# Router logits of the FFN layer: the product computed with experts on partitions and turned back, with the last LayerNorm transposes moved ahead of it

A Trainium2 kernel in raw Bass, reviewed for correctness before it was run.

## The reference

~~~python
import numpy as np
import jax
import jax.numpy as jnp
def _softmax(x, axis=-1):
    return jax.nn.softmax(x, axis=axis)
def _gelu(x):
    return jax.nn.gelu(x, approximate=True)
def _silu(x):
    return jax.nn.silu(x)
def _sigmoid(x):
    return jax.nn.sigmoid(x)
def _layernorm(x, axis=-1, eps=1e-05):
    m = jnp.mean(x, axis=axis, keepdims=True)
    v = jnp.var(x, axis=axis, keepdims=True)
    return (x - m) / jnp.sqrt(v + eps)
def _scatter_add(tgt, idx, src, axis=0):
    return tgt.at[idx].add(src)
def _segment_sum(src, seg, n):
    return jax.ops.segment_sum(src, seg, n)
kernel_name = 'mk_gnn_ffn_d1_gnn_r8_cb85c2'
def setup_inputs(seed: int=0):
    np.random.seed(seed)
    _w = jnp.asarray
    def _rec_inputs():
        import jax
        import jax.numpy as jnp
        _gk = jax.random.key(seed)
        x = -0.0005963 + 1.001 * jax.random.normal(jax.random.fold_in(_gk, 1), (384, 1024), jnp.float32)
        src = jax.random.randint(jax.random.fold_in(_gk, 2), (6144,), 0, 384, jnp.int32)
        dst = jax.random.randint(jax.random.fold_in(_gk, 3), (6144,), 0, 384, jnp.int32)
        _o = jnp.argsort(dst, stable=True)
        src = src[_o]
        dst = dst[_o]
        edge_type_5 = jax.random.randint(jax.random.fold_in(_gk, 12), (6144,), 0, 5, jnp.int32)
        return (x, src, dst, edge_type_5)
    x, src, dst, edge_type_5 = _rec_inputs()
    def _L0_gnn_setup():
        import jax, jax.numpy as jnp
        import numpy as np
        N = 384
        E = 12288
        IN_F = 1024
        OUT_F = 1024
        H = 16
        D = OUT_F // H
        NUM_ETYPES = 4
        def _build_mask(edge_index, edge_type, edge_type_weights, dtype):
            src, dst = (edge_index[0], edge_index[1])
            w = jax.nn.softplus(edge_type_weights)
            mask = jnp.full((N, N), -jnp.inf, dtype=dtype)
            mask = mask.at[src, dst].set(w[edge_type - 1])
            diag = jnp.diagonal(mask)
            idx = jnp.arange(N)
            mask = mask.at[idx, idx].set(jnp.where(jnp.isneginf(diag), w[3], diag))
            return mask
        key = jax.random.key(seed)
        ks = jax.random.split(key, 20)
        p = lambda k, shape: jax.random.normal(k, shape, dtype=jnp.float32) * 0.02
        return {'x': jax.random.normal(ks[0], (N, IN_F), dtype=jnp.float32), 'edge_index': jax.random.randint(ks[1], (2, E), 0, N), 'edge_type': jax.random.randint(ks[2], (E,), 1, NUM_ETYPES + 1), 'edge_type_weights': jnp.ones((NUM_ETYPES,), jnp.float32) + 0.1 * jax.random.normal(ks[3], (NUM_ETYPES,), dtype=jnp.float32), 'wq': p(ks[4], (OUT_F, IN_F)), 'bq': p(ks[5], (OUT_F,)), 'wk': p(ks[6], (OUT_F, IN_F)), 'bk': p(ks[7], (OUT_F,)), 'wv': p(ks[8], (OUT_F, IN_F)), 'bv': p(ks[9], (OUT_F,)), 'wiq': p(ks[10], (OUT_F, OUT_F)), 'biq': p(ks[11], (OUT_F,)), 'wik': p(ks[12], (OUT_F, OUT_F)), 'bik': p(ks[13], (OUT_F,)), 'wiv': p(ks[14], (OUT_F, OUT_F)), 'biv': p(ks[15], (OUT_F,)), 'wo': p(ks[16], (OUT_F, OUT_F)), 'bo': p(ks[17], (OUT_F,))}
    _L0_gnn_all = _L0_gnn_setup()
    _L0_gnn_in = {k: v for k, v in _L0_gnn_all.items() if k in ('edge_type_weights', 'wq', 'bq', 'wk', 'bk', 'wv', 'bv', 'wiq', 'biq', 'wik', 'bik', 'wiv', 'biv', 'wo', 'bo')}
    del _L0_gnn_all
    def _L0_ffn_setup():
        import jax, jax.numpy as jnp
        import numpy as np
        B, S, D = (2, 256, 1024)
        H, E, P, K = (8, 8, 128, 2)
        SCALE = 1.0 / np.sqrt(P)
        def _get_sel_gate(x, w, route_scale):
            logits = jnp.einsum('bsd,ed->bse', x, w).astype(jnp.float32)
            raw = logits.reshape(x.shape[0], x.shape[1], H, E)
            probs = jax.nn.sigmoid(raw)
            vals, idx = jax.lax.top_k(probs, K)
            vals = vals / jnp.clip(vals.sum(-1, keepdims=True), 1e-09)
            vals = vals * route_scale
            gate = (jax.nn.one_hot(idx, E, dtype=vals.dtype) * vals[..., None]).sum(-2)
            return gate
        key = jax.random.key(seed)
        ks = jax.random.split(key, 8)
        std = 1.0 / np.sqrt(D)
        return {'x': jax.random.normal(ks[0], (B, S, D), jnp.float32), 'q_w': jax.random.normal(ks[1], (H * P, D), jnp.float32) * std, 'k_w': jax.random.normal(ks[2], (H * P, D), jnp.float32) * std, 'v_w': jax.random.normal(ks[3], (H * E, D, P), jnp.float32) * std, 'o_w': jax.random.normal(ks[4], (H * E, P, D), jnp.float32) * (1.0 / np.sqrt(H * P)), 'sel_v_w': jax.random.normal(ks[5], (H * E, D), jnp.float32) * std, 'sel_o_w': jax.random.normal(ks[6], (H * E, D), jnp.float32) * std, 'route_scale': jnp.ones((1,), jnp.float32)}
    _L0_ffn_all = _L0_ffn_setup()
    _L0_ffn_in = {k: v for k, v in _L0_ffn_all.items() if k in ('q_w', 'k_w', 'v_w', 'o_w', 'sel_v_w', 'sel_o_w', 'route_scale')}
    del _L0_ffn_all
    return {'x': x, 'src': src, 'dst': dst, 'edge_type_5': edge_type_5, 'L0_gnn_edge_type_weights': _L0_gnn_in['edge_type_weights'], 'L0_gnn_wq': _L0_gnn_in['wq'], 'L0_gnn_bq': _L0_gnn_in['bq'], 'L0_gnn_wk': _L0_gnn_in['wk'], 'L0_gnn_bk': _L0_gnn_in['bk'], 'L0_gnn_wv': _L0_gnn_in['wv'], 'L0_gnn_bv': _L0_gnn_in['bv'], 'L0_gnn_wiq': _L0_gnn_in['wiq'], 'L0_gnn_biq': _L0_gnn_in['biq'], 'L0_gnn_wik': _L0_gnn_in['wik'], 'L0_gnn_bik': _L0_gnn_in['bik'], 'L0_gnn_wiv': _L0_gnn_in['wiv'], 'L0_gnn_biv': _L0_gnn_in['biv'], 'L0_gnn_wo': _L0_gnn_in['wo'], 'L0_gnn_bo': _L0_gnn_in['bo'], 'L0_ffn_q_w': _L0_ffn_in['q_w'], 'L0_ffn_k_w': _L0_ffn_in['k_w'], 'L0_ffn_v_w': _L0_ffn_in['v_w'], 'L0_ffn_o_w': _L0_ffn_in['o_w'], 'L0_ffn_sel_v_w': _L0_ffn_in['sel_v_w'], 'L0_ffn_sel_o_w': _L0_ffn_in['sel_o_w'], 'L0_ffn_route_scale': _L0_ffn_in['route_scale']}
def reference(x, src, dst, edge_type_5, L0_gnn_edge_type_weights, L0_gnn_wq, L0_gnn_bq, L0_gnn_wk, L0_gnn_bk, L0_gnn_wv, L0_gnn_bv, L0_gnn_wiq, L0_gnn_biq, L0_gnn_wik, L0_gnn_bik, L0_gnn_wiv, L0_gnn_biv, L0_gnn_wo, L0_gnn_bo, L0_ffn_q_w, L0_ffn_k_w, L0_ffn_v_w, L0_ffn_o_w, L0_ffn_sel_v_w, L0_ffn_sel_o_w, L0_ffn_route_scale):
    import jax
    import jax.numpy as jnp
    def _L0_gnn_ref(x, edge_index, edge_type, edge_type_weights, wq, bq, wk, bk, wv, bv, wiq, biq, wik, bik, wiv, biv, wo, bo):
        import jax, jax.numpy as jnp
        import numpy as np
        N = 384
        E = 12288
        IN_F = 1024
        OUT_F = 1024
        H = 16
        D = OUT_F // H
        NUM_ETYPES = 4
        def _build_mask(edge_index, edge_type, edge_type_weights, dtype):
            src, dst = (edge_index[0], edge_index[1])
            w = jax.nn.softplus(edge_type_weights)
            mask = jnp.full((N, N), -jnp.inf, dtype=dtype)
            mask = mask.at[src, dst].set(w[edge_type - 1])
            diag = jnp.diagonal(mask)
            idx = jnp.arange(N)
            mask = mask.at[idx, idx].set(jnp.where(jnp.isneginf(diag), w[3], diag))
            return mask
        q = x @ wq.T + bq
        k = x @ wk.T + bk
        v = x @ wv.T + bv
        q2 = (q @ wiq.T + biq).reshape(N, H, D).transpose(1, 0, 2)
        k2 = (k @ wik.T + bik).reshape(N, H, D).transpose(1, 0, 2)
        v2 = (v @ wiv.T + biv).reshape(N, H, D).transpose(1, 0, 2)
        mask = _build_mask(edge_index, edge_type, edge_type_weights, x.dtype)
        scale = 1.0 / np.sqrt(D).astype(np.float32)
        scores = jnp.einsum('hnd,hmd->hnm', q2, k2) * scale + mask[None]
        attn = jax.nn.softmax(scores, axis=-1)
        out = jnp.einsum('hnm,hmd->hnd', attn, v2)
        out = out.transpose(1, 0, 2).reshape(N, OUT_F)
        return out @ wo.T + bo
    def _L0_ffn_ref(x, q_w, k_w, v_w, o_w, sel_v_w, sel_o_w, route_scale):
        import jax, jax.numpy as jnp
        import numpy as np
        B, S, D = (2, 256, 1024)
        H, E, P, K = (8, 8, 128, 2)
        SCALE = 1.0 / np.sqrt(P)
        def _get_sel_gate(x, w, route_scale):
            logits = jnp.einsum('bsd,ed->bse', x, w).astype(jnp.float32)
            raw = logits.reshape(x.shape[0], x.shape[1], H, E)
            probs = jax.nn.sigmoid(raw)
            vals, idx = jax.lax.top_k(probs, K)
            vals = vals / jnp.clip(vals.sum(-1, keepdims=True), 1e-09)
            vals = vals * route_scale
            gate = (jax.nn.one_hot(idx, E, dtype=vals.dtype) * vals[..., None]).sum(-2)
            return gate
        rs = route_scale[0]
        gate_v = _get_sel_gate(x, sel_v_w, rs)
        gate_o = _get_sel_gate(x, sel_o_w, rs)
        q = jnp.einsum('bsd,hpd->bhsp', x, q_w.reshape(H, P, D))
        k = jnp.einsum('bsd,hpd->bhsp', x, k_w.reshape(H, P, D))
        xv = jnp.einsum('bsd,hedp->bshep', x, v_w.reshape(H, E, D, P))
        v = jnp.einsum('bshep,bshe->bhsp', xv, gate_v)
        att = jax.nn.softmax(jnp.einsum('bhqp,bhkp->bhqk', q, k) * SCALE, axis=-1)
        ctx = jnp.einsum('bhqk,bhkp->bqhp', att, v)
        weighted = ctx[:, :, :, None, :] * gate_o[..., None]
        out = jnp.einsum('bshep,hepd->bsd', weighted, o_w.reshape(H, E, P, D))
        return out
    edge_index = jnp.stack([src, dst])
    x = x + _L0_gnn_ref(_layernorm(x, axis=-1), edge_index, edge_type_5, L0_gnn_edge_type_weights, L0_gnn_wq, L0_gnn_bq, L0_gnn_wk, L0_gnn_bk, L0_gnn_wv, L0_gnn_bv, L0_gnn_wiq, L0_gnn_biq, L0_gnn_wik, L0_gnn_bik, L0_gnn_wiv, L0_gnn_biv, L0_gnn_wo, L0_gnn_bo)
    x = x + _L0_ffn_ref(_layernorm(x, axis=-1)[None], L0_ffn_q_w, L0_ffn_k_w, L0_ffn_v_w, L0_ffn_o_w, L0_ffn_sel_v_w, L0_ffn_sel_o_w, L0_ffn_route_scale)[0]
    return x
_drawn_inputs = setup_inputs
def setup_inputs(seed=0):
    import zlib
    import numpy as np
    out = dict(_drawn_inputs(seed))
    spreads = {}
    factors = {'L0_gnn_edge_type_weights': 5.419,
     'L0_gnn_wq': 3.821,
     'L0_gnn_bq': 8.0,
     'L0_gnn_wk': 3.618,
     'L0_gnn_bk': 8.0,
     'L0_gnn_bv': 4.381,
     'L0_gnn_wiq': 3.536,
     'L0_gnn_biq': 8.0,
     'L0_gnn_wik': 3.309,
     'L0_gnn_bik': 8.0,
     'L0_gnn_biv': 3.586}
    for name, (base, spread) in spreads.items():
        noise = np.random.default_rng([zlib.crc32(name.encode()), seed]).standard_normal(out[name].shape)
        drawn = base * np.exp(spread * noise) if base else spread * noise
        out[name] = jnp.asarray(drawn.astype(out[name].dtype))
    for name, factor in factors.items():
        out[name] = (out[name] * factor).astype(out[name].dtype)
    return out
~~~

## The kernel before

This version passed the check below.

Parts that the change does not touch are left out, as marked.

~~~python
import concourse.bass as bass
from concourse import mybir
from contextlib import ExitStack
P = 128
N = 384
NT = N // P
D = 1024
KT = D // P
HALF = D // 2
EDGES = 6144
CHUNKS = EDGES // P
GD = 64
PAIRS = D // P
FH = 8
FE = 8
GROUPS = 2 * FH
EPS = 1e-5
GNN_SCALE = 1.0 / 8.0
FFN_SCALE = float(P) ** -0.5
NO_EDGE = -(2.0 ** 120)
RING = 3
U_PAIR = 3 * PAIRS
U_WO = U_PAIR + 3 * PAIRS
U_ROUTER = U_WO + 8
U_HEAD = U_ROUTER + 1
SLOTS = 13
SLOT_TILES = SLOTS * P
OVER = 5
# ... lines 29 to 50 left out
PLACE = {name: U_HEAD + n for n, name in enumerate(laid_out())}
UNITS = U_HEAD + len(PLACE)
R = {name: U_HEAD + n for n, name in enumerate(ring_order())}
assert U_ROUTER % RING == 2
LN_BANKS = (6, 7, 3, 4, 5, 0)
WO_BANKS = ((3, 4, 5), (0, 1, 2))
LN_STEPS = 2 * NT
RF = 2
VF = ((2, 3, 4), (0, 1, 2))
SF = TF = (5, 6, 7)
YF = ((3, 4), (5, 6))
OF_LAST = ((5, 6, 7), (0, 1, 2))
STAGES = 9
SOLO = 3
PIECE = CHUNKS // PAIRS
REPEATED = 2.0 ** 20
def q_bank(h):
    return 3 if h == 1 else 1
def k_bank(h):
# ... lines 70 to 82 left out
class Tally:
# ... lines 84 to 90 left out
    def enter(self, turn, per_turn):
        self.start, self.per_turn = self.n, per_turn
        self.turns = turn * per_turn
    def leave(self, turns):
        assert self.n - self.start == self.per_turn, (self.n - self.start, self.per_turn)
        self.n, self.turns = self.start + self.per_turn * turns, 0
def gnn_switch_kernel(nc, x_in, units, biases, bo, edge_type_weights, route_scale, edge_cols, src_row, dst_row, out):
    fp32, f32r, bf16 = mybir.dt.float32, mybir.dt.float32r, mybir.dt.bfloat16
    fp16, int32 = mybir.dt.float16, mybir.dt.int32
    ALU, ACT, AX = mybir.AluOpType, mybir.ActivationFunctionType, mybir.AxisListType.X
    ctx = ExitStack()
    with ctx:
        def sb(name, shape, dt):
            return ctx.enter_context(nc.sbuf_tensor(name, shape, dt))
        def sem(name):
            return ctx.enter_context(nc.semaphore(name))
# ... lines 107 to 139 left out
        S = scratch[:, 0:6 * N].rearrange("p (t n) -> p t n", t=6)
        v2T = scratch[:, 5760:5760 + N]
        route = scratch[:, 0:3072].rearrange("p (a g e) -> p a g e", a=8, e=FE)
        F = scratch[:, 3072:3072 + NT * N].rearrange("p (t n) -> p t n", t=NT)
# ... lines 144 to 193 left out
        bank = [ctx.enter_context(nc.psum_tensor(f"bank{i}", [P, 512], fp32)) for i in range(8)]
        slots_dram = nc.dram_tensor("slots_scratch", (SLOT_TILES, P), fp32).ap()
        sums_dram = nc.dram_tensor("sums_scratch", (2 * N, D), fp32).ap()
        mask_dram = nc.dram_tensor("mask_scratch", (N * N, 1), fp32).ap()
# ... lines 198 to 217 left out
                                                          sem("k2_lo_done"))
        v2T_ready, v2_back, v2_hi_done, v2_lo_done = (sem("v2T_ready"), sem("v2_back"), sem("v2_hi_done"),
                                                      sem("v2_lo_done"))
        scores_done, max_ready, exp_done, norm_done = (sem("scores_done"), sem("max_ready"), sem("exp_done"),
                                                       sem("norm_done"))
        probs_T, pT_hi_done, pT_lo_done = sem("probs_T"), sem("pT_hi_done"), sem("pT_lo_done")
        pair_out = sem("pair_out")
        oT_hi_done, oT_lo_done, bo_added = sem("oT_hi_done"), sem("oT_lo_done"), sem("bo_added")
        router_exp, gates_ready = sem("router_exp"), sem("gates_ready")
        ffn_consts, zeros_ready, zeros_landed = sem("ffn_consts"), sem("zeros_ready"), sem("zeros_landed")
        chosen_ready, ranks_done, ranks_copied = sem("chosen_ready"), sem("ranks_done"), sem("ranks_copied")
        slots_known = sem("slots_known")
        context_T, gated_rows_ready = sem("context_T"), sem("gated_rows_ready")
        gated_rows_landed, slots_landed = sem("gated_rows_landed"), sem("slots_landed")
        hots_ready, rows_found, rows_known = sem("hots_ready"), sem("rows_found"), sem("rows_known")
        slots_T, gcT_hi_done, gcT_lo_done = sem("slots_T"), sem("gcT_hi_done"), sem("gcT_lo_done")
        y_done, y_act, y_dve = sem("y_done"), sem("y_act"), sem("y_dve")
        y_landed = [sem(f"y_landed{b}") for b in range(STAGES)]
        gated_T, sums_landed, sums_added = sem("gated_T"), [sem(f"sums_landed{t}") for t in range(NT)], sem("sums_added")
        fq_hi_done, fq_lo_done, fk_hi_done, fk_lo_done = (sem("fq_hi_done"), sem("fq_lo_done"), sem("fk_hi_done"),
                                                          sem("fk_lo_done"))
        v_gated, fv_hi_done, fv_lo_done = sem("v_gated"), sem("fv_hi_done"), sem("fv_lo_done")
        f_scores, f_max, f_exp, f_norm = sem("f_scores"), sem("f_max"), sem("f_exp"), sem("f_norm")
        f_probs_T, f_pT_hi, f_pT_lo = sem("f_probs_T"), sem("f_pT_hi"), sem("f_pT_lo")
        f_context, context_ready = sem("f_context"), sem("context_ready")
        gated_ready, gc_hi_done, gc_lo_done, out_added = (sem("gated_ready"), sem("gc_hi_done"), sem("gc_lo_done"),
                                                          sem("out_added"))
        o_landed, o_hi_ready, o_lo_ready = [sem(f"o_landed{t}") for t in range(NT)], sem("o_hi_ready"), sem("o_lo_ready")
        x_stored, out_stored = sem("x_stored"), sem("out_stored")
        def out_part(table, n):
            return table[:, n // 2 * 2:n // 2 * 2 + 2, n % 2 * HALF:(n % 2 + 1) * HALF]
        def stage(h, i):
            b = i % STAGES
            if b < 4:
                return y_rows[(b + 3) % 4]
            if b < 6:
                return w_raw[:, borrowed(h, b - 4) % RING, :]
            return x[:, b - 6, :]
        def turned(chunk):
            return bank[5][:, P:2 * P] if chunk == 3 else bank[(7, 6, 7)[chunk]][:]
        def gc_at(table, e):
            return table[e] if e < 2 else table[2][:, e - 2, :]
        gc_his = q2_hi[:], k2_hi[:], large[:, 0:6 * N].rearrange("p (e n) -> p e n", e=6)
        gc_los = q2_lo[:], k2_lo[:], large[:, 2560:2560 + 6 * N].rearrange("p (e n) -> p e n", e=6)
        bo_row = mask8[:].rearrange("p t n -> p (t n)")[:, 0:D]
        x_tiles = x_in.rearrange("(t p) d -> p t d", p=P)
        out_tiles = out.rearrange("(t p) d -> p t d", p=P)
        block = ctx.enter_context(nc.Block())
        @block.sync
        def _(sp):
            def load_x(t):
                sp.dma_start(x[:, t, :], x_tiles[:, t, :]).then_inc(x_landed[t], 16)
            def load_first(s):
                sp.dma_start(w_raw[:, s, :], units[s]).then_inc(raw_landed[s], 16)
            for f in range(2):
                cols = slice(f * HALF, (f + 1) * HALF)
                sp.dma_start(x[:, 0, cols], x_tiles[:, 0, cols]).then_inc((x0_landed, x_landed[0])[f], 16)
            load_x(1)
            load_x(2)
            load_first(0)
            load_first(1)
            sp.dma_start(rows[:, 0, :], src_row[0].partition_broadcast(P)).then_inc(rows_landed, 16)
            sp.dma_start(rows[:, 1, :], dst_row[0].partition_broadcast(P)).then_inc(rows_landed, 16)
            load_first(2)
            sp.dma_start(bo_row, bo.partition_broadcast(P)).then_inc(bo_landed, 16)
            sp.wait_ge(pool_consts, 3)
            for t, others in enumerate((slice(1, 3), slice(0, 3, 2), slice(0, 2))):
                sp.dma_start(mask_blocks[:, t, others, :],
                             no_edge.unsqueeze(1).to_broadcast([P, 2, P])).then_inc(no_edge_landed, 16)
            with sp.Fori(1, U_PAIR // RING) as turn:
                for s in range(RING):
                    sp.wait_ge(lo_ready[s], turn)
                    sp.dma_start(w_raw[:, s, :], units[turn * RING + s]).then_inc(raw_landed[s], 16)
            with sp.Fori(U_PAIR // RING, U_PAIR // RING + 4) as turn:
                for s in range(RING):
                    sp.wait_ge(lo_ready[s], turn)
                    sp.dma_start(w_raw[:, s, :], units[turn * RING + s]).then_inc(raw_landed[s], 16)
            sp.wait_ge(zeros_ready, 1)
            sp.dma_start(sums_dram[N:2 * N, :].rearrange("(p r) d -> p (r d)", p=P).rearrange("p (c d) -> p c d", d=P),
                         zeros[:].unsqueeze(1).to_broadcast([P, 3 * KT, P])).then_inc(zeros_landed, 16)
            sp.dma_start(slots_dram.rearrange("(a p) d -> p a d", p=P),
                         zeros[:].unsqueeze(1).to_broadcast([P, SLOTS, P])).then_inc(zeros_landed, 16)
            with sp.Fori(U_PAIR // RING + 4, U_HEAD // RING) as turn:
                for s in range(RING):
                    sp.wait_ge(lo_ready[s], turn)
                    sp.dma_start(w_raw[:, s, :], units[turn * RING + s]).then_inc(raw_landed[s], 16)
            def load_unit(*name):
                r = R[name]
                sp.wait_ge(lo_ready[r % RING], r // RING)
                if name[0] != "k" and name[0] != "q":
                    for b in (4, 5):
# ... lines 309 to 329 left out
            for i in range(8):
                load_unit("v", 0, i)
                if i == 2:
                    sp.wait_ge(out_added, 2 * NT)
                    sp.dma_start(sums_dram[0:N, :].rearrange("(t p) d -> p t d", p=P), x[:]).then_inc(x_stored, 16)
            load_unit("q", 1)
# ... lines 336 to 358 left out
            for f in range(2):
                for t in range(NT):
                    sp.wait_ge(out_added, 2 * NT + NT * f + t + 1)
                    sp.dma_start(out_tiles[:, t, f * HALF:(f + 1) * HALF],
                                 x[:, t, f * HALF:(f + 1) * HALF]).then_inc(out_stored, 16)
            sp.wait_ge(out_stored, 16 * 2 * NT)
        @block.gpsimd
        def _(pool):
# ... lines 367 to 380 left out
            def make_lo(u, s):
                pool.wait_ge(hi_ready, u + 1)
                pool.tensor_tensor(w_lo[:, s, :], w_raw[:, s, :], w_hi[:, s, :].bitcast(fp32),
                                   ALU.subtract).then_inc(lo_ready[s], 1)
            def scatter(cells, values, landed):
                pool.indirect_dma_start(out=mask_dram, out_offset=bass.IndirectOffsetOnAxis(ap=cells, axis=0),
# ... lines 387 to 429 left out
            def lo_of(*name):
# ... lines 431 to 433 left out
                pool.tensor_tensor(w_lo[:, s, :], w_raw[:, s, :], w_hi[:, s, :].bitcast(fp32),
                                   ALU.subtract).then_inc(lo_ready[s], 1)
            def scatter_rows(h, k, t):
                if k == 0 and t == 0:
# ... lines 438 to 496 left out
        def _(act):
# ... lines 498 to 500 left out
            for dst, src in ((etw[:], edge_type_weights.partition_broadcast(P)), (bias[:], biases),
                             (rs[:], route_scale.partition_broadcast(P))):
                act.dma_start(dst, src).then_inc(consts_landed, 16)
            def hi_at(base, step, per):
                first, turn = base
# ... lines 506 to 508 left out
                act.wait_ge(raw_landed[s], turn * (16 * per // RING) + landed)
                act.wait_ge(unit_used, turn * per + (u - (RING - 1)))
                act.activation(w_hi[:, s, :], w_raw[:, s, :], ACT.Copy).then_inc(hi_ready, 1)
            def hi_fixed(u, fresh=False):
                s = u % RING
                act.wait_ge(raw_landed[s], 16 * (u // RING + 1))
                if not fresh:
                    act.wait_ge(unit_used, u - (RING - 1))
                act.activation(w_hi[:, s, :], w_raw[:, s, :], ACT.Copy).then_inc(hi_ready, 1)
            def normalise(turn, t):
                act.wait_ge(rstd_ready, turn * NT + t + 1)
                act.activation(normed[:, t, :], x[:, t, :], ACT.Identity, scale=rstd[:, t:t + 1],
                               bias=shift[:, t:t + 1]).then_inc(normed_ready, 1)
            def hT_his(turn, t):
                for f in range(2):
                    n = 2 * t + f
                    act.wait_ge(normed_T, turn * LN_STEPS + n + 1)
                    act.activation(hT_hi[:, 4 * f:4 * f + 4, t * P:(t + 1) * P],
                                   bank[LN_BANKS[n]][:].rearrange("p (k n) -> p k n", k=4),
                                   ACT.Copy).then_inc(hT_hi_done, 1)
            def load_rows(piece_words):
                act.dma_start(rows[:, 0, :], src_row[piece_words].partition_broadcast(P)).then_inc(rows_landed, 16)
# ... lines 531 to 546 left out
            with act.Fori(0, PAIRS) as j:
                for i, dst in enumerate((qT_hi, kT_hi, vT_hi)):
                    act.wait_ge(unit_used, j * 3 + i + 1)
                    act.activation(dst[:, j, :], bank[i][:, 0:N], ACT.Identity,
                                   bias=bias[:, i, bass.ds(j, 1)]).then_inc(qkv_hi_done, 1)
# ... lines 552 to 555 left out
            def q2_hi_of(turn, b):
                act.wait_ge(unit_used, U_PAIR + 1 + turn * 3)
                act.activation(q2_hi[:], bank[6][:, 0:N], ACT.Identity, bias=b).then_inc(q2_hi_done, 1)
            def k2_hi_of(turn, b, at=6):
                act.wait_ge(unit_used, U_PAIR + 2 + turn * 3)
                act.activation(k2_hi[:], bank[at][:, 0:N], ACT.Identity, bias=b).then_inc(k2_hi_done, 1)
            def v2_hi_of(pair):
                act.wait_ge(v2_back, pair + 1)
                act.activation(v2_hi.rearrange("p t (a d) -> p t a d", a=2)[:, :, :, 0:GD],
                               bank[7][:, 0:N].rearrange("p (t a d) -> p t a d", t=NT, a=2),
                               ACT.Copy).then_inc(v2_hi_done, 1)
            def pT_hi_of(pair, head, group=None):
                banks = NT * (head if group is None else group)
                for m in range(NT):
                    act.wait_ge(probs_T, pair * 6 + NT * head + m + 1)
                    act.activation(pT_hi[:, head, m, :], bank[banks + m][:, 0:N], ACT.Copy).then_inc(pT_hi_done, 1)
            def exp_of(pair, head):
                act.wait_ge(max_ready, pair * 2 + head + 1)
# ... lines 574 to 577 left out
            def oT_hi_of(pair, at):
                act.wait_ge(pair_out, pair + 1)
                act.activation(oT_hi[:, at, :], bank[7][:, 0:N], ACT.Copy).then_inc(oT_hi_done, 1)
            q2_hi_of(0, bias[:, 3, 0:1])
            hi_fixed(U_PAIR + 3)
# ... lines 583 to 591 left out
                q2_hi_of(j, bias[:, 3, bass.ds(j, 1)])
                v2_hi_of(j - 1)
                pT_hi_of(j - 1, 0)
                hi_at((U_PAIR, j), 3, 3)
                pT_hi_of(j - 1, 1)
                k2_hi_of(j, bias[:, 4, bass.ds(j, 1)])
                hi_at((U_PAIR, j), 4, 3)
                oT_hi_of(j - 1, j - 1)
                exp_of(j, 0)
                exp_of(j, 1)
            hi_fixed(U_WO + 2)
            pT_hi_of(PAIRS - 1, 0)
            v2_hi_of(PAIRS - 1)
            hi_fixed(U_WO + 3)
            pT_hi_of(PAIRS - 1, 1, 0)
            hi_fixed(U_WO + 4)
            oT_hi_of(PAIRS - 1, PAIRS - 1)
            for u in range(U_WO + 5, U_ROUTER + 1):
                hi_fixed(u)
            normalise(1, 0)
            normalise(1, 1)
            hT_his(1, 0)
            normalise(1, 2)
            hT_his(1, 1)
            hi_fixed(U_ROUTER + 1)
            hT_his(1, 2)
            hi_fixed(U_ROUTER + 2)
            act.wait_ge(unit_used, U_ROUTER + 1)
            act.activation(route[:, 0].rearrange("p g e -> p (g e)"), bank[RF][:, 0:N], ACT.Exp,
                           scale=-1.0).then_inc(router_exp, 1)
            def f_hi_of(dst, b, done, need):
                act.wait_ge(unit_used, need)
                act.activation(dst[:], bank[b][:, 0:N], ACT.Copy).then_inc(done, 1)
            def f_exp_of(head):
                if head > 1:
                    act.wait_ge(y_landed[0], landed(head - 1, 0))
                for t in range(NT):
                    act.wait_ge(f_max, head * NT + t + 1)
                    act.activation(F[:, t, :], bank[SF[t]][:, 0:N], ACT.Exp, bias=neg_mx[:, t:t + 1],
                                   scale=FFN_SCALE, accum_out=row_sum[:, t:t + 1]).then_inc(f_exp, 1)
            def fv_hi_of(head):
                act.wait_ge(v_gated, head * 6 + 6)
                act.activation(v2_hi[:, :, 0:P], v_sum, ACT.Copy).then_inc(fv_hi_done, 1)
            def f_pT_hi_of(head, banks=TF):
                for m in range(NT):
                    act.wait_ge(f_probs_T, head * NT + m + 1)
                    act.activation(pT_hi[:, 0, m, :], bank[banks[m]][:, 0:N], ACT.Copy).then_inc(f_pT_hi, 1)
            def context_of(head):
                act.wait_ge(f_context, head + 1)
                act.activation(context, bank[context_bank(head)][:, 0:N], ACT.Copy).then_inc(context_ready, 1)
            def hi_ring(*name):
                r = R[name]
                s = r % RING
                act.wait_ge(raw_landed[s], 16 * (r // RING + 1))
                act.wait_ge(unit_used, r - (RING - 1))
                act.activation(w_hi[:, s, :], w_raw[:, s, :], ACT.Copy).then_inc(hi_ready, 1)
            def hi_out(h, n):
                act.wait_ge(o_landed[n % NT], 16 * (h * len(range(n % NT, 8, NT)) + n // NT + 1))
                if h:
                    act.wait_ge(y_done, SLOTS * h)
                act.activation(out_part(o_hi, n), x[:, n % NT, :].rearrange("p (k n) -> p k n", k=2),
                               ACT.Copy).then_inc(o_hi_ready, 1)
            def q_hi(h):
                f_hi_of(q2_hi, q_bank(h), fq_hi_done, R["q", h] + 1)
            def k_hi(h):
                f_hi_of(k2_hi, k_bank(h), fk_hi_done, R["k", h] + 1)
            def gcT_hi_of(h, chunk):
                order = (0, 1, 3, 2).index(chunk)
                act.wait_ge(slots_T, 4 * h + order + 1)
                act.activation(gcT_hi[chunk], turned(chunk), ACT.Copy).then_inc(gcT_hi_done, 1)
            def y_out(h, i, f):
                n = h * SLOTS + i
                act.wait_ge(y_done, n + 1)
                if f == 0:
                    if n >= STAGES:
                        act.wait_ge(y_landed[i % STAGES], landed(h, i % STAGES) + 16 * (i // STAGES))
                    if 4 <= i < 6:
                        r = borrowed(h, i - 4)
                        act.wait_ge(lo_ready[r % RING], r // RING + 1)
                act.activation(stage(h, i)[:, f * HALF:(f + 1) * HALF], bank[YF[i % 2][f]][:],
                               ACT.Copy).then_inc(y_act, 1)
            def gc_hi_of(e):
                act.wait_ge(gated_T, e + 1)
                if e >= 2:
                    act.wait_ge(y_done, SLOTS * (FH - 1))
                act.activation(gc_at(gc_his, e), bank[1 + e % 2][:, 0:N], ACT.Copy).then_inc(gc_hi_done, 1)
            hi_ring("v", 0, 0)
            q_hi(0)
# ... lines 680 to 728 left out
            def load_sums(n):
# ... lines 730 to 732 left out
                dst = x[:, n, :] if n < NT else y_rows[n - NT]
                act.dma_start(dst, sums_dram[n * P:(n + 1) * P, :]).then_inc(sums_landed[n % NT], 16)
            gc_hi_of(3)
            hi_ring("d", 3)
# ... lines 737 to 745 left out
        def _(dve):
# ... lines 747 to 757 left out
            def hT_los(turn, t):
                for f in range(2):
                    n = 2 * t + f
                    dve.wait_ge(hT_hi_done, turn * LN_STEPS + n + 1)
                    to = (slice(None), slice(4 * f, 4 * f + 4), slice(t * P, (t + 1) * P))
                    dve.tensor_tensor(hT_lo[to], bank[LN_BANKS[n]][:].rearrange("p (k n) -> p k n", k=4),
                                      hT_hi[to].bitcast(fp32), ALU.subtract).then_inc(hT_lo_done, 1)
            dve.wait_ge(x0_landed, 16)
            layer_stats(0, 0)
# ... lines 767 to 789 left out
            def make_lo(turn, s):
                dve.wait_ge(hi_ready, turn * RING + (s + 1))
                dve.tensor_tensor(w_lo[:, s, :], w_raw[:, s, :], w_hi[:, s, :].bitcast(fp32),
                                  ALU.subtract).then_inc(lo_ready[s], 1)
            make_lo(0, 1)
            dve.wait_ge(etw_exp, 1)
            dve.tensor_scalar(w8[:], w8[:], 1.0, None, ALU.add).then_inc(etw_exp1, 1)
            def qkv_lo_of(j, i, dst, hi):
                dve.wait_ge(qkv_hi_done, j * 3 + i + 1)
                dve.scalar_tensor_tensor(dst[:, j, :], bank[i][:, 0:N], bias[:, i, bass.ds(j, 1)],
# ... lines 800 to 953 left out
            G = NT * GROUPS
# ... lines 955 to 1071 left out
            def gate_values(head, g, need):
                dve.wait_ge(unit_used, need)
                for ts in ((0,), (1, 2)):
                    for e in range(4):
# ... lines 1076 to 1110 left out
            def lo_of(*name):
# ... lines 1112 to 1114 left out
                dve.tensor_tensor(w_lo[:, s, :], w_raw[:, s, :], w_hi[:, s, :].bitcast(fp32),
                                  ALU.subtract).then_inc(lo_ready[s], 1)
            def lo_out(h, n):
                dve.wait_ge(o_hi_ready, 8 * h + n + 1)
# ... lines 1119 to 1150 left out
            def y_out(h, i):
# ... lines 1152 to 1155 left out
                if 4 <= i < 6:
                    r = borrowed(h, i - 4)
                    dve.wait_ge(lo_ready[r % RING], r // RING + 1)
                dve.tensor_copy(stage(h, i)[:, HALF:D], bank[YF[i % 2][1]][:]).then_inc(y_dve, 1)
            def gate_rows_of(h):
# ... lines 1161 to 1168 left out
            def add_out_tile(f, t, banks):
                dve.tensor_tensor(x[:, t, f * HALF:(f + 1) * HALF], bank[banks[t]][:, 0:HALF],
                                  x[:, t, f * HALF:(f + 1) * HALF], ALU.add).then_inc(out_added, 1)
            def add_out(f, need, banks):
                dve.wait_ge(unit_used, need)
                for t in range(NT):
                    add_out_tile(f, t, banks)
# ... lines 1176 to 1246 left out
                gate_context(e + 2)
            for e in range(3, FE):
                gc_lo_of(e)
                if e + 2 < FE:
                    gate_context(e + 2)
            for t in range(NT):
                add_sums(t)
            dve.wait_ge(sums_added, NT)
            add_out(0, R["d", 3] + 1, OF_LAST[0])
            for t in range(NT):
                if t < NT - 1:
                    dve.wait_ge(tile_done, NT - 1 + t + 1)
                else:
                    dve.wait_ge(unit_used, R["d", 7] + 1)
                add_out_tile(1, t, OF_LAST[1])
        @block.tensor
        def _(pe):
            def three(dst, a_hi, a_lo, b_hi, b_lo, first, last):
                pe.matmul(dst, a_hi, b_hi, start=first, stop=False)
                pe.matmul(dst, a_hi, b_lo, start=False, stop=False)
                return pe.matmul(dst, a_lo, b_hi, start=False, stop=last)
            def unit_ready(turns, u):
                pe.wait_ge(lo_ready[u % RING], turns + (u // RING + 1))
                return u % RING
            def column_unit(turns, u, dst, b_hi, b_lo):
                s = unit_ready(turns, u)
                for k in range(KT):
                    c = slice(k * P, (k + 1) * P)
                    last = three(dst[:, 0:N], w_hi[:, s, c], w_lo[:, s, c], b_hi[:, k, :], b_lo[:, k, :], k == 0,
                                 k == KT - 1)
                last.then_inc(unit_used, 1)
            def row_unit(turns, u, banks, a_hi, a_lo, i, third=None, second_half=None):
                s = unit_ready(turns, u)
                for kk in range(2):
                    c = slice(kk * HALF, (kk + 1) * HALF)
                    if kk and second_half:
                        pe.wait_ge(*second_half)
                    for t in range(NT):
                        tok = slice(t * P, (t + 1) * P)
                        k = 2 * i + kk
                        if third and t == 2 and k == 0:
                            pe.wait_ge(*third)
                        last = three(bank[banks[t]][:, 0:HALF], a_hi[:, k, tok], a_lo[:, k, tok], w_hi[:, s, c],
                                     w_lo[:, s, c], k == 0, k == KT - 1)
                last.then_inc(unit_used, 1)
            def closing_row_unit(u, banks, a_hi, a_lo):
                s = unit_ready(0, u)
                for t in range(NT):
                    tok = slice(t * P, (t + 1) * P)
                    for kk in range(2):
                        c = slice(kk * HALF, (kk + 1) * HALF)
                        k = 6 + kk
                        last = three(bank[banks[t]][:, 0:HALF], a_hi[:, k, tok], a_lo[:, k, tok], w_hi[:, s, c],
                                     w_lo[:, s, c], False, k == KT - 1)
                    last.then_inc(unit_used if t == NT - 1 else tile_done, 1)
            def turn(dst, src):
                return pe.transpose(dst, src, ident[:])
            def normed_turns(turns, t):
                if turns == 0 and t == NT - 1:
                    pe.wait_ge(last_normed, 1)
                else:
                    pe.wait_ge(normed_ready, turns * (NT - 1) + t + 1)
                for f in range(2):
                    n = 2 * t + f
# ... lines 1311 to 1315 left out
            for t in range(NT):
                normed_turns(0, t)
            pe.wait_ge(hT_lo_done, LN_STEPS)
            for i in range(3):
                column_unit(0, i, bank[i], hT_hi, hT_lo)
# ... lines 1321 to 1380 left out
                         second_half=second_half)
            pe.wait_ge(max_ready, PAIRS * 2)
            project(0)
            probs_of(PAIRS - 1, 0)
            values_back(PAIRS - 1)
            project(1)
            pe.wait_ge(pT_lo_done, PAIRS * 6 - NT)
            probs_of(PAIRS - 1, 1, 0)
            project(2)
            attend(PAIRS - 1)
            project(3, (oT_lo_done, PAIRS))
            project(4)
            project(5)
            s_6, s_7 = unit_ready(0, U_WO + 6), unit_ready(0, U_WO + 7)
            for t in range(NT):
                tok = slice(t * P, (t + 1) * P)
                for k in range(4, KT):
                    s = s_7 if k > 5 else s_6
                    c = slice(k % 2 * HALF, (k % 2 + 1) * HALF)
                    last = three(bank[WO_BANKS[1][t]][:, 0:HALF], oT_hi[:, k, tok], oT_lo[:, k, tok], w_hi[:, s, c],
                                 w_lo[:, s, c], False, k == KT - 1)
                    if t == NT - 1 and k == 5:
                        last.then_inc(unit_used, 1)
                last.then_inc(unit_used if t == NT - 1 else tile_done, 1)
            def router(t):
                pe.wait_ge(hT_lo_done, LN_STEPS + 2 * t + 2)
                tok = slice(t * P, (t + 1) * P)
                for k in range(KT):
                    c = slice(k * P, (k + 1) * P)
                    s = U_ROUTER % RING
                    last = three(bank[RF][:, tok], hT_hi[:, k, tok], hT_lo[:, k, tok], w_hi[:, s, c], w_lo[:, s, c],
                                 k == 0, k == KT - 1)
                return last
            normed_turns(1, 0)
            normed_turns(1, 1)
            pe.wait_ge(lo_ready[U_ROUTER % RING], U_ROUTER // RING + 1)
            pe.wait_ge(out_added, 2 * NT)
            router(0)
            normed_turns(1, 2)
            router(1)
            router(2).then_inc(unit_used, 1)
            def value_unit(h, i):
                g = i // 4
                third = (v_gated, h * 6 + 1) if g else None
                row_unit(0, R["v", h, i], VF[g], hT_hi, hT_lo, i % 4, third)
            def f_scores_of(head):
                pe.wait_ge(fq_lo_done, head + 1)
                pe.wait_ge(fk_lo_done, head + 1)
                for t in range(NT):
                    tok = slice(t * P, (t + 1) * P)
                    three(bank[SF[t]][:, 0:N], q2_hi[:, tok], q2_lo[:, tok], k2_hi[:], k2_lo[:], True,
                          True).then_inc(f_scores, 1)
            def f_probs_of(head, banks=TF):
                pe.wait_ge(f_norm, head * NT + NT)
                for m in range(NT):
                    for t in range(NT):
                        last = turn(bank[banks[m]][:, t * P:(t + 1) * P], F[:, t, m * P:(m + 1) * P])
                    last.then_inc(f_probs_T, 1)
            def f_attend(head):
                pe.wait_ge(fv_lo_done, head + 1)
                for m in range(NT):
                    pe.wait_ge(f_pT_lo, head * NT + m + 1)
                    last = three(bank[context_bank(head)][:, 0:N], v2_hi[:, m, 0:P],
                                 v2_lo[:, m, 0:P], pT_hi[:, 0, m, :], pT_lo[:, 0, m, :], m == 0, m == NT - 1)
                last.then_inc(f_context, 1)
# ... lines 1446 to 1489 left out
                c = slice(i % 4 * P, (i % 4 + 1) * P)
                a_hi, a_lo = gcT_hi[i // 4][:, c], gcT_lo[i // 4][:, c]
                if i < FE:
                    if i % 2 == 0:
                        pe.wait_ge(o_lo_ready, 8 * h + i + 2)
                    e = i
                else:
                    c = h * OVER + i - FE
                    e = pe.value_load(over_expert[0:1, c:c + 1], min_val=0, max_val=FE - 1)
                for f in range(2):
                    if i < FE:
                        b_hi, b_lo = o_hi[:, e, f * HALF:(f + 1) * HALF], o_lo[:, e, f * HALF:(f + 1) * HALF]
                    else:
                        b_hi, b_lo = (a[:, bass.ds(e, 1), f * HALF:(f + 1) * HALF].rearrange("p e n -> p (e n)")
                                      for a in (o_hi, o_lo))
                    last = three(bank[YF[i % 2][f]][:], a_hi, a_lo, b_hi, b_lo, True, True)
                last.then_inc(y_done, 1)
            def gated_turns(e):
                pe.wait_ge(gated_ready, e + 1)
                if e >= 2:
                    pe.wait_ge(gc_lo_done, e - 1)
                for t in range(NT):
                    last = turn(bank[1 + e % 2][:, t * P:(t + 1) * P], gated[:, e % 2, t * P:(t + 1) * P])
                last.then_inc(gated_T, 1)
            column_unit(0, R["q", 0], bank[q_bank(0)], hT_hi, hT_lo)
            column_unit(0, R["k", 0], bank[k_bank(0)], hT_hi, hT_lo)
            pe.wait_ge(router_exp, 1)
            for i in range(4):
                value_unit(0, i)
            f_scores_of(0)
            value_unit(0, 4)
            value_unit(0, 5)
            rank_outputs()
            value_unit(0, 6)
            value_unit(0, 7)
            pe.wait_ge(ranks_copied, 1)
            f_probs_of(0)
            pe.wait_ge(v_gated, NT)
            column_unit(0, R["q", 1], bank[q_bank(1)], hT_hi, hT_lo)
            pe.wait_ge(f_pT_lo, NT)
            column_unit(0, R["k", 1], bank[k_bank(1)], hT_hi, hT_lo)
            f_attend(0)
            for h in range(1, FH):
                pe.wait_ge(context_ready, h)
                if h == 1:
                    pe.wait_ge(fq_lo_done, 2)
                else:
                    pe.wait_ge(y_act, act_rows(SLOTS * (h - 1)))
                    pe.wait_ge(y_dve, dve_rows(SLOTS * (h - 1)))
# ... lines 1539 to 1572 left out
            def dense_unit(n):
# ... lines 1574 to 1576 left out
                for kk in range(2):
# ... lines 1578 to 1580 left out
                    for t in range(NT):
                        tok = slice(t * P, (t + 1) * P)
                        last = three(bank[OF_LAST[f][t]][:, 0:HALF], gc_at(gc_his, k)[:, tok], gc_at(gc_los, k)[:, tok],
                                     w_hi[:, s, c], w_lo[:, s, c], k == 0, k == KT - 1)
                last.then_inc(unit_used, 1)
            gated_turns(3)
            pe.wait_ge(y_act, act_rows(SLOTS * (FH - 1)))
# ... lines 1588 to 1597 left out
            for t in range(NT):
                tok = slice(t * P, (t + 1) * P)
                for kk in range(2):
                    c = slice(kk * HALF, (kk + 1) * HALF)
                    last = three(bank[OF_LAST[1][t]][:, 0:HALF], gc_at(gc_his, 6 + kk)[:, tok], gc_at(gc_los, 6 + kk)[:, tok],
                                 w_hi[:, s, c], w_lo[:, s, c], False, kk == 1)
                last.then_inc(unit_used if t == NT - 1 else tile_done, 1)
def kernel(**inputs):
    import numpy as np
# ... lines 1607 to 1648 left out
    args = [nc.dram_tensor(f"in_{name}", v.shape, mybir.dt.from_np(v.dtype), kind="ExternalInput").ap()
            for name, v in arrays.items()]
    out = nc.dram_tensor("out_x", (N, D), mybir.dt.float32, kind="ExternalOutput").ap()
# ... lines 1652 to 1655 left out
~~~

## The change

The router product used 128-column moving operands, one token tile at a time. The new version makes it an ordinary `column_unit`, with the router weights stationary and all 384 tokens moving, so the logits come out as [128 logits, 384 tokens]. ScalarE copies them to SBUF, and TensorE transposes the three blocks back into the same PSUM bank, so the Exp sees the old layout. The transposes sit inside the first q projection, after two of its k steps, so that TensorE has work while the copy runs.

~~~diff
--- before.py
+++ after.py
@@ -238,8 +238,9 @@
                                                           sem("fk_lo_done"))
         v_gated, fv_hi_done, fv_lo_done = sem("v_gated"), sem("fv_hi_done"), sem("fv_lo_done")
         f_scores, f_max, f_exp, f_norm = sem("f_scores"), sem("f_max"), sem("f_exp"), sem("f_norm")
         f_probs_T, f_pT_hi, f_pT_lo = sem("f_probs_T"), sem("f_pT_hi"), sem("f_pT_lo")
+        logits_ready, logits_back = sem("logits_ready"), sem("logits_back")
         f_context, context_ready = sem("f_context"), sem("context_ready")
         gated_ready, gc_hi_done, gc_lo_done, out_added = (sem("gated_ready"), sem("gc_hi_done"), sem("gc_lo_done"),
                                                           sem("out_added"))
         o_landed, o_hi_ready, o_lo_ready = [sem(f"o_landed{t}") for t in range(NT)], sem("o_hi_ready"), sem("o_lo_ready")
@@ -259,8 +260,9 @@
             return table[e] if e < 2 else table[2][:, e - 2, :]
         gc_his = q2_hi[:], k2_hi[:], large[:, 0:6 * N].rearrange("p (e n) -> p e n", e=6)
         gc_los = q2_lo[:], k2_lo[:], large[:, 2560:2560 + 6 * N].rearrange("p (e n) -> p e n", e=6)
         bo_row = mask8[:].rearrange("p t n -> p (t n)")[:, 0:D]
+        logits_T = scratch[:, 3072:3072 + N]
         x_tiles = x_in.rearrange("(t p) d -> p t d", p=P)
         out_tiles = out.rearrange("(t p) d -> p t d", p=P)
         block = ctx.enter_context(nc.Block())
         @block.sync
@@ -612,12 +614,14 @@
             normalise(1, 1)
             hT_his(1, 0)
             normalise(1, 2)
             hT_his(1, 1)
+            hT_his(1, 2)
             hi_fixed(U_ROUTER + 1)
-            hT_his(1, 2)
             hi_fixed(U_ROUTER + 2)
             act.wait_ge(unit_used, U_ROUTER + 1)
+            act.activation(logits_T, bank[RF][:, 0:N], ACT.Copy).then_inc(logits_ready, 1)
+            act.wait_ge(logits_back, 1)
             act.activation(route[:, 0].rearrange("p g e -> p (g e)"), bank[RF][:, 0:N], ACT.Exp,
                            scale=-1.0).then_inc(router_exp, 1)
             def f_hi_of(dst, b, done, need):
                 act.wait_ge(unit_used, need)
@@ -1267,11 +1271,13 @@
                 return pe.matmul(dst, a_lo, b_hi, start=False, stop=last)
             def unit_ready(turns, u):
                 pe.wait_ge(lo_ready[u % RING], turns + (u // RING + 1))
                 return u % RING
-            def column_unit(turns, u, dst, b_hi, b_lo):
+            def column_unit(turns, u, dst, b_hi, b_lo, between=None):
                 s = unit_ready(turns, u)
                 for k in range(KT):
+                    if between and k == 2:
+                        between()
                     c = slice(k * P, (k + 1) * P)
                     last = three(dst[:, 0:N], w_hi[:, s, c], w_lo[:, s, c], b_hi[:, k, :], b_lo[:, k, :], k == 0,
                                  k == KT - 1)
                 last.then_inc(unit_used, 1)
@@ -1401,25 +1407,20 @@
                                  w_lo[:, s, c], False, k == KT - 1)
                     if t == NT - 1 and k == 5:
                         last.then_inc(unit_used, 1)
                 last.then_inc(unit_used if t == NT - 1 else tile_done, 1)
-            def router(t):
-                pe.wait_ge(hT_lo_done, LN_STEPS + 2 * t + 2)
-                tok = slice(t * P, (t + 1) * P)
-                for k in range(KT):
-                    c = slice(k * P, (k + 1) * P)
-                    s = U_ROUTER % RING
-                    last = three(bank[RF][:, tok], hT_hi[:, k, tok], hT_lo[:, k, tok], w_hi[:, s, c], w_lo[:, s, c],
-                                 k == 0, k == KT - 1)
-                return last
-            normed_turns(1, 0)
-            normed_turns(1, 1)
-            pe.wait_ge(lo_ready[U_ROUTER % RING], U_ROUTER // RING + 1)
-            pe.wait_ge(out_added, 2 * NT)
-            router(0)
-            normed_turns(1, 2)
-            router(1)
-            router(2).then_inc(unit_used, 1)
+            def router():
+                pe.wait_ge(hT_lo_done, 2 * LN_STEPS)
+                pe.wait_ge(out_added, 2 * NT)
+                column_unit(0, U_ROUTER, bank[RF], hT_hi, hT_lo)
+            def logit_turns():
+                pe.wait_ge(logits_ready, 1)
+                for t in range(NT):
+                    last = turn(bank[RF][:, t * P:(t + 1) * P], logits_T[:, t * P:(t + 1) * P])
+                last.then_inc(logits_back, 1)
+            for t in range(NT):
+                normed_turns(1, t)
+            router()
             def value_unit(h, i):
                 g = i // 4
                 third = (v_gated, h * 6 + 1) if g else None
                 row_unit(0, R["v", h, i], VF[g], hT_hi, hT_lo, i % 4, third)
@@ -1510,9 +1511,9 @@
                     pe.wait_ge(gc_lo_done, e - 1)
                 for t in range(NT):
                     last = turn(bank[1 + e % 2][:, t * P:(t + 1) * P], gated[:, e % 2, t * P:(t + 1) * P])
                 last.then_inc(gated_T, 1)
-            column_unit(0, R["q", 0], bank[q_bank(0)], hT_hi, hT_lo)
+            column_unit(0, R["q", 0], bank[q_bank(0)], hT_hi, hT_lo, logit_turns)
             column_unit(0, R["k", 0], bank[k_bank(0)], hT_hi, hT_lo)
             pe.wait_ge(router_exp, 1)
             for i in range(4):
                 value_unit(0, i)
~~~

## The check

The check is the build for the chip, then a run in the instruction-level simulator with its race detector on. The run must end, and the outputs must be finite and agree with the reference within bounds. The ways it can end:

A. it passes
B. a data race: two accesses to the same memory (SBUF, PSUM or DRAM) that nothing orders, a PSUM bank conflict among them
C. a semaphore race: a wait that different increments can meet, or an increment or clear that is not ordered with a wait and can change what the wait sees
D. deadlock or hang: instructions wait on each other for ever, whether the build finds the cycle, the simulator stops, or the run times out
E. NaN or inf turns up in an output or on the way
F. wrong values: finite, but they differ from the reference by more than the check allows
G. a read of memory that was never written or still holds another tile's data, or an access out of bounds
H. the build refuses the kernel: no space, an operand or instruction that the hardware rules do not allow, or a check of the builder such as low-precision accumulation
I. the chip stops the program with an error

## The review, before the run

Constants: NT = 3, LN_STEPS = 6, U_ROUTER = 56, U_HEAD = 57, RF = 2.

**Cycle between engines (highest risk).** ScalarE now stops at `act.wait_ge(logits_back, 1)`. That increment comes from `logit_turns`, which runs at k == 2 of the q(0) unit. TensorE first passes `unit_ready` for that unit. From `hi_fixed(U_ROUTER + 1)`, `hi_fixed(U_ROUTER + 2)` and then `hi_ring("v", 0, 0)`, q(0) is taken to be unit 57 in slot 0, needing `lo_ready[0] >= 20`.
- The hi half of unit 57 is issued on ScalarE before the new wait. It needs only `unit_used >= 55` and the landed load, so that side is free.
- The lo half is made in code not shown. If VectorE made it after waiting for `router_exp`, there would be a cycle. VectorE's `lo_of` is defined after the gate code, while GpSimd has `make_lo(u, s)` and an early `lo_of`. GpSimd is therefore the likely producer, waiting only for `hi_ready >= 58`.
- Unit 58 may come later without harm, since k(0) follows the transposes.

**ScalarE reorder.** `hT_his(1, 2)` now precedes `hi_fixed(U_ROUTER + 1)`. It needs `normed_T` 11 and 12 from `normed_turns(1, 2)`. Those need the third `normalise`, which ScalarE has already issued. No cycle.

**`normed_turns(1, 2)` ahead of the `out_added` wait.** It writes banks 5 and 0, which held Wo results. The explicit wait now comes later. The order remains through data: `normalise(1, 2)` waits for `rstd_ready` 6, whose statistics need tile 2 of x after both halves are added. That add is the last of six on VectorE. The old `normed_turns(1, 1)` wrote banks 3 and 4 under the same kind of chain, and that version passed.

**Bank 2.** Each handover is ordered:
- The last Wo read precedes the router through `pe.wait_ge(out_added, 2 * NT)`.
- The router precedes the Copy through `unit_used` 57.
- The Copy precedes the transposes through `logits_ready`.
- The transposes precede the Exp through `logits_back`.
- The Exp precedes value units in `VF[0]` = (2, 3, 4) through the kept `pe.wait_ge(router_exp, 1)`.

No other engine can be reading raw logits from bank 2. TensorE overwrites it after `router_exp` alone, so such a reader would already have raced.

**Open accumulation in bank 1.** q(0) is only partly done when the transposes write bank 2. The Trainium skill's page "PSUM — Partial Sum Buffer" says a starting matmul clears written bits only in its own bank, so the q sum survives.

**`logits_T`.** It is `scratch[:, 3072:3456]`, fully written before it is read. It lies beyond `route` (0:3072) and `S` (0:2304), and below `v2T` (5760). It overlaps `F`, which is first written by `f_exp_of(0)`, after ScalarE has passed `logits_back`. If `normed` were a view of this region, its reads by TensorE precede the router in program order. Hidden views cannot be fully excluded.

**Counts.** `logits_ready` and `logits_back` have one increment and one wait each. The router still gives one `unit_used`. `hT_lo_done` 12 equals the old wait for the third tile. The slot 2 wait is 19, as before. Two more semaphores should fit.

**Layout.** The router weights keep k*P slices, so swapping operands gives the transpose of each old block. Block t returns to columns t*128 with tokens on partitions, matching `route[:, 0]`. The Copy is fp32, and `F` is already transposed from the same tensor, so the dtypes are accepted.

**Numerics.** The same three product terms are summed with the two cross terms in the other order. Only a near-exact tie in the top two could flip.

Least trust: the hidden producer of the lo half of unit 57.

A 86%, B 4%, C 1%, D 5%, E 0.5%, F 2%, G 0.5%, H 0.5%, I 0.5%.
Forecast: A.

## The result

The version passed the check. It also gave the right result on a Trainium2 chip.

## An earlier try

An earlier version of this change deadlocked:

~~~text
DeadlockException: Deadlock detected!
simulate(): machine quiescent with 30 timeline(s) still parked — deadlock:
  core 0 I-175: parked on SemWait { wait: SyncWait { sync_type: semaphore, id: 107, ant_name: Some("lo_ready2"), wait_mode: sem_ge_imm, wait_value: Some(20), wait_reg: None }, receive_overhead_ns: 0 }
  core 0 I-1859: parked on SemWait { wait: SyncWait { sync_type: semaphore, id: 213, ant_name: Some("logits_back"), wait_mode: sem_ge_imm, wait_value: Some(1), wait_reg: None }, receive_overhead_ns: 8 }
  core 0 I-1861: parked on DeviceAcquire { device: Engine { engine: Activation, component: WAIT_STAGE }, role: OTHER, parts: DeviceParts { mask: 65535, mode: 0 } }
  core 0 I-3392: parked on SemWait { wait: SyncWait { sync_type: semaphore, id: 162, ant_name: Some("router_exp"), wait_mode: sem_ge_imm, wait_value: Some(1), wait_reg: None }, receive_overhead_ns: 7 }
  core 0 I-3394: parked on DeviceAcquire { device: Engine { engine: DVE, component: WAIT_STAGE }, role: OTHER, parts: DeviceParts { mask: 65535, mode: 0 } }
  core 0 I-3396: parked on DeviceAcquire { device: Engine { engine: DVE, component: WAIT_STAGE }, role: OTHER, parts: DeviceParts { mask: 65535, mode: 0 } }
[cut]
~~~

From that version to this one:

~~~diff
--- before.py
+++ after.py
@@ -1506,19 +1506,19 @@
                     last = three(bank[YF[i % 2][f]][:], a_hi, a_lo, b_hi, b_lo, True, True)
                 last.then_inc(y_done, 1)
             def gated_turns(e):
                 pe.wait_ge(gated_ready, e + 1)
                 if e >= 2:
                     pe.wait_ge(gc_lo_done, e - 1)
                 for t in range(NT):
                     last = turn(bank[1 + e % 2][:, t * P:(t + 1) * P], gated[:, e % 2, t * P:(t + 1) * P])
                 last.then_inc(gated_T, 1)
-            column_unit(0, R["q", 0], bank[q_bank(0)], hT_hi, hT_lo)
+            column_unit(0, R["q", 0], bank[q_bank(0)], hT_hi, hT_lo, logit_turns)
             column_unit(0, R["k", 0], bank[k_bank(0)], hT_hi, hT_lo)
             pe.wait_ge(router_exp, 1)
             for i in range(4):
                 value_unit(0, i)
             f_scores_of(0)
             value_unit(0, 4)
             value_unit(0, 5)
             rank_outputs()
             value_unit(0, 6)
~~~

## Which parts matter

Each of these was run through the same check:

- the change without its part at lines 616 to 620 (from `hi_fixed(U_ROUTER + 1)`) of the kernel before: deadlocked ("DeadlockException: Deadlock detected! / simulate(): machine quiescent with 55 timeline(s) still parked — deadlock: /   core 0 I-177: parked on SemWait { wait: SyncWait { sync_type: semaphore, id: 105, ant_name: Some("lo_ready0"), wait_mode: sem_ge_imm, wait_value: Some(21), wait_reg: None }, receive_overhead_ns: 0 }")

## Why

**The handshake through bank 2.** The code orders every handover. The router's `column_unit` raises `unit_used` to 57, and ScalarE's `act.wait_ge(unit_used, U_ROUTER + 1)` precedes the Copy. The Copy raises `logits_ready`, which `logit_turns` awaits before it overwrites the bank. The last transpose raises `logits_back`, which the Exp awaits. The kept `pe.wait_ge(router_exp, 1)` then stands before the value units reuse bank 2.

**The increment must really be emitted.** The earlier try differs in one line: q(0) was called without `logit_turns`, so the function was defined and never run.
- Code order on ScalarE: Copy, `act.wait_ge(logits_back, 1)`, Exp with its `router_exp` increment, later `hi_ring("v", 0, 0)`.
- Code order on TensorE: router, q(0), k(0), then `pe.wait_ge(router_exp, 1)`.
- No emitted instruction raised `logits_back`. The tool shows I-1859 parked on it and I-3392 parked on `router_exp`, behind the Exp that never ran.

**The other half of the handshake.** The run without lines 616 to 620 drops the Copy and its `logits_ready` increment. On TensorE, `pe.wait_ge(logits_ready, 1)` comes inside q(0) at k == 2, ahead of that unit's `unit_used` increment, so q(0) never closes. The printed wait fits: `lo_ready0` at 21 means the lo half of unit 60 (60 // 3 + 1). Its hi half needs `unit_used` of 58, which only q(0), unit 57, would give. That run therefore deadlocks for want of the Copy. It says nothing about the moved `hT_his(1, 2)`.

**The lo half of unit 57.** q(0) needs `lo_ready0` at 20 before it can reach the transposes. In the earlier try I-175 waits for `lo_ready2` at 20. This fits the load of unit 62, since `load_unit` waits for r // RING = 20. In ring order the loads of units 60 and 61 come first and need `lo_ready0` and `lo_ready1` at 20. So the lo halves of 57 and 58 were finished while `router_exp` was still at zero. This assumes loads in ring order. The tool line does not name I-175's engine.

**Place of the callback.** Unit 57's hi half is issued ahead of the new ScalarE wait. `hi_ring("v", 0, 0)` comes after it. A callback placed behind `pe.wait_ge(router_exp, 1)`, or inside the first value unit, would close a cycle with the Exp (not run).

**Values.** q(0) accumulates in bank 1 while the transposes write bank 2, so its open sum is untouched. Had both used one bank, the three transposes would have overwritten all 384 columns of that open sum (not run). The swapped operands give [logits, tokens], and each 128-column block turns back to its old place. `logits_T` is scratch columns 3072 to 3455, which `F` first uses after the Exp. The pass, with the race detector on, found nothing in the lines left out that disturbs this.

**Not settled.** The runs do not show whether the move of `hT_his(1, 2)` was needed, which engine makes unit 57's lo half, or whether the kernel became faster.

## On a chip

The result on a Trainium2 chip was also right, so what remains open includes what one run cannot show, such as another timing or another process state. The Trainium skill's page "PSUM — Partial Sum Buffer" says that two engines in one bank and quadrant at once raise an error, and the semaphores quoted above keep ScalarE and TensorE apart in bank 2. Speed on the chip is shown by nothing here.

## The review in hindsight

The forecast was right. The step that decided it was the cycle check: it put unit 57's hi half ahead of `act.wait_ge(logits_back, 1)` and asked what q(0) needs before it reaches k == 2. The review's count of semaphores also matched `logits_ready` and `logits_back` one for one, and those are the increments whose absence stopped the two failing runs.

The review named the lo half of unit 57 as the place of least trust, and that was the right link to doubt. Its choice, "GpSimd is therefore the likely producer", was a guess about lines left out. The runs do not name the engine. The semaphore counts in the earlier try indicate, if loads go in ring order, that this lo half does not wait for `router_exp` or `logits_back`, which is what that step of the argument needed.

## What to carry to other kernels

When an engine gains a wait on work done inside a callback of another engine, check that the callback is really passed and called: a function that is defined and never run leaves its semaphore at zero. List what the host unit needs before the callback point, and check for each item, on whichever engine makes it, that nothing it depends on stands behind the new wait. In a deadlock report, turn a parked ring count such as `lo_ready` back into a unit number; with the code order it can also tell which lo halves had already finished.
